# Exchange of the x staging buffers, earlier reloads for the next sample and the stage-2 tail, and a fully unrolled sample schedule

A Trainium2 kernel in raw Bass, reviewed for correctness before it was run.

## The reference

~~~python
import numpy as np
import jax
import jax.numpy as jnp
def _softmax(x, axis=-1):
    return jax.nn.softmax(x, axis=axis)
def _gelu(x):
    return jax.nn.gelu(x, approximate=True)
def _silu(x):
    return jax.nn.silu(x)
def _sigmoid(x):
    return jax.nn.sigmoid(x)
def _layernorm(x, axis=-1, eps=1e-5):
    m = jnp.mean(x, axis=axis, keepdims=True)
    v = jnp.var(x, axis=axis, keepdims=True)
    return (x - m) / jnp.sqrt(v + eps)
def _scatter_add(tgt, idx, src, axis=0):
    return tgt.at[idx].add(src)
def _segment_sum(src, seg, n):
    return jax.ops.segment_sum(src, seg, n)
kernel_name = 'mk_conv_seq_d1_conv_nchw128_f49940'
def setup_inputs(seed: int = 0):
    np.random.seed(seed)
    _w = jnp.asarray
    def _rec_inputs():
        import jax
        import jax.numpy as jnp
        _gk = jax.random.key(seed)
        x = -8.015e-05 + 0.9999 * jax.random.normal(jax.random.fold_in(_gk, 1), (16, 128, 160, 160), jnp.float32)
        return x
    x = _rec_inputs()
    def _L0_conv_setup():
        import jax, jax.numpy as jnp
        import numpy as np
        B, C, H, W = (16, 128, 160, 160)
        C2 = C // 2
        KS1 = [3, 5]
        KS2 = [7, 9, 11]
        DIL2 = 3
        def _dwconv(x, w, b, dilation):
            k = w.shape[-1]
            pad = dilation * (k // 2)
            y = jax.lax.conv_general_dilated(x, w, window_strides=(1, 1), padding=[(pad, pad), (pad, pad)], rhs_dilation=(dilation, dilation), dimension_numbers=('NCHW', 'OIHW', 'NCHW'), feature_group_count=x.shape[1])
            return y + b[None, :, None, None]
        def _route(x, att_w, att_b, conv_ws, conv_bs, dilation):
            pooled = x.mean(axis=(2, 3))
            logits = pooled @ att_w.T + att_b
            weights = jax.nn.softmax(logits, axis=1)
            idx = jnp.argmax(weights, axis=1)
            outs = jnp.stack([_dwconv(x, w, b, dilation) for w, b in zip(conv_ws, conv_bs)], axis=1)
            sel = jnp.take_along_axis(outs, idx[:, None, None, None, None], axis=1)[:, 0]
            return sel
        key = jax.random.key(seed)
        ks = jax.random.split(key, 20)
        s = 0.05
        inp = {'x': jax.random.normal(ks[0], (B, C, H, W), jnp.float32)}
        inp['proj_w'] = jax.random.normal(ks[1], (C2, C), jnp.float32) * s
        for i, k in enumerate(KS1):
            inp[f'dw1_w{k}'] = jax.random.normal(ks[2 + i], (C2, 1, k, k), jnp.float32) * s
            inp[f'dw1_b{k}'] = jnp.zeros((C2,), jnp.float32)
        for i, k in enumerate(KS2):
            inp[f'dw2_w{k}'] = jax.random.normal(ks[5 + i], (C2, 1, k, k), jnp.float32) * s
            inp[f'dw2_b{k}'] = jnp.zeros((C2,), jnp.float32)
        inp['att1_w'] = jax.random.normal(ks[9], (len(KS1), C2), jnp.float32) * s
        inp['att1_b'] = jnp.zeros((len(KS1),), jnp.float32)
        inp['att2_w'] = jax.random.normal(ks[10], (len(KS2), C2), jnp.float32) * s
        inp['att2_b'] = jnp.zeros((len(KS2),), jnp.float32)
        inp['sp_w'] = jax.random.normal(ks[11], (2, 2, 7, 7), jnp.float32) * s
        inp['sp_b'] = jnp.zeros((2,), jnp.float32)
        return inp
    _L0_conv_all = _L0_conv_setup()
    _L0_conv_in = {k: v for k, v in _L0_conv_all.items() if k in ('proj_w', 'dw1_w3', 'dw1_b3', 'dw1_w5', 'dw1_b5', 'dw2_w7', 'dw2_b7', 'dw2_w9', 'dw2_b9', 'dw2_w11', 'dw2_b11', 'att1_w', 'att1_b', 'att2_w', 'att2_b', 'sp_w', 'sp_b', )}
    del _L0_conv_all
    return {
        "x": x,
        "L0_conv_proj_w": _L0_conv_in["proj_w"],
        "L0_conv_dw1_w3": _L0_conv_in["dw1_w3"],
        "L0_conv_dw1_b3": _L0_conv_in["dw1_b3"],
        "L0_conv_dw1_w5": _L0_conv_in["dw1_w5"],
        "L0_conv_dw1_b5": _L0_conv_in["dw1_b5"],
        "L0_conv_dw2_w7": _L0_conv_in["dw2_w7"],
        "L0_conv_dw2_b7": _L0_conv_in["dw2_b7"],
        "L0_conv_dw2_w9": _L0_conv_in["dw2_w9"],
        "L0_conv_dw2_b9": _L0_conv_in["dw2_b9"],
        "L0_conv_dw2_w11": _L0_conv_in["dw2_w11"],
        "L0_conv_dw2_b11": _L0_conv_in["dw2_b11"],
        "L0_conv_att1_w": _L0_conv_in["att1_w"],
        "L0_conv_att1_b": _L0_conv_in["att1_b"],
        "L0_conv_att2_w": _L0_conv_in["att2_w"],
        "L0_conv_att2_b": _L0_conv_in["att2_b"],
        "L0_conv_sp_w": _L0_conv_in["sp_w"],
        "L0_conv_sp_b": _L0_conv_in["sp_b"],
    }
def reference(x, L0_conv_proj_w, L0_conv_dw1_w3, L0_conv_dw1_b3, L0_conv_dw1_w5, L0_conv_dw1_b5, L0_conv_dw2_w7, L0_conv_dw2_b7, L0_conv_dw2_w9, L0_conv_dw2_b9, L0_conv_dw2_w11, L0_conv_dw2_b11, L0_conv_att1_w, L0_conv_att1_b, L0_conv_att2_w, L0_conv_att2_b, L0_conv_sp_w, L0_conv_sp_b):
    import jax
    import jax.numpy as jnp
    def _L0_conv_ref(x, proj_w, dw1_w3, dw1_b3, dw1_w5, dw1_b5, dw2_w7, dw2_b7, dw2_w9, dw2_b9, dw2_w11, dw2_b11, att1_w, att1_b, att2_w, att2_b, sp_w, sp_b):
        import jax, jax.numpy as jnp
        import numpy as np
        B, C, H, W = (16, 128, 160, 160)
        C2 = C // 2
        KS1 = [3, 5]
        KS2 = [7, 9, 11]
        DIL2 = 3
        def _dwconv(x, w, b, dilation):
            k = w.shape[-1]
            pad = dilation * (k // 2)
            y = jax.lax.conv_general_dilated(x, w, window_strides=(1, 1), padding=[(pad, pad), (pad, pad)], rhs_dilation=(dilation, dilation), dimension_numbers=('NCHW', 'OIHW', 'NCHW'), feature_group_count=x.shape[1])
            return y + b[None, :, None, None]
        def _route(x, att_w, att_b, conv_ws, conv_bs, dilation):
            pooled = x.mean(axis=(2, 3))
            logits = pooled @ att_w.T + att_b
            weights = jax.nn.softmax(logits, axis=1)
            idx = jnp.argmax(weights, axis=1)
            outs = jnp.stack([_dwconv(x, w, b, dilation) for w, b in zip(conv_ws, conv_bs)], axis=1)
            sel = jnp.take_along_axis(outs, idx[:, None, None, None, None], axis=1)[:, 0]
            return sel
        x_proj = jnp.einsum('bchw,oc->bohw', x, proj_w)
        att1 = _route(x_proj, att1_w, att1_b, [dw1_w3, dw1_w5], [dw1_b3, dw1_b5], 1)
        att2 = _route(att1, att2_w, att2_b, [dw2_w7, dw2_w9, dw2_w11], [dw2_b7, dw2_b9, dw2_b11], DIL2)
        out = jnp.concatenate([att1, att2], axis=1)
        avg_att = out.mean(axis=1, keepdims=True)
        max_att = out.max(axis=1, keepdims=True)
        att = jnp.concatenate([avg_att, max_att], axis=1)
        att = jax.lax.conv_general_dilated(att, sp_w, (1, 1), [(3, 3), (3, 3)], dimension_numbers=('NCHW', 'OIHW', 'NCHW'))
        att = jax.nn.sigmoid(att + sp_b[None, :, None, None])
        gate = att[:, 0:1] + att[:, 1:2]
        return out * gate + x
    def _gn(v, G=32, eps=1e-5):
        B_, C_, H_, W_ = v.shape
        g = v.reshape(B_, G, C_ // G, H_, W_)
        m = jnp.mean(g, axis=(2, 3, 4), keepdims=True)
        s = jnp.var(g, axis=(2, 3, 4), keepdims=True)
        return ((g - m) / jnp.sqrt(s + eps)).reshape(v.shape)
    def _ln_c(v, eps=1e-6):
        m = jnp.mean(v, axis=1, keepdims=True)
        s = jnp.var(v, axis=1, keepdims=True)
        return (v - m) / jnp.sqrt(s + eps)
    def _ln_t(v, eps=1e-5):
        m = jnp.mean(v, axis=-1, keepdims=True)
        s = jnp.var(v, axis=-1, keepdims=True)
        return (v - m) / jnp.sqrt(s + eps)
    def _to_tokens(v):
        B_, C_, H_, W_ = v.shape
        return v.reshape(B_, C_, H_ * W_).transpose(0, 2, 1)
    def _from_tokens(t, like):
        B_, C_, H_, W_ = like.shape
        return t.transpose(0, 2, 1).reshape(B_, C_, H_, W_)
    x = _L0_conv_ref(x, L0_conv_proj_w, L0_conv_dw1_w3, L0_conv_dw1_b3, L0_conv_dw1_w5, L0_conv_dw1_b5, L0_conv_dw2_w7, L0_conv_dw2_b7, L0_conv_dw2_w9, L0_conv_dw2_b9, L0_conv_dw2_w11, L0_conv_dw2_b11, L0_conv_att1_w, L0_conv_att1_b, L0_conv_att2_w, L0_conv_att2_b, L0_conv_sp_w, L0_conv_sp_b)
    return x
_drawn_inputs = setup_inputs
def setup_inputs(seed=0):
    import zlib
    import numpy as np
    out = dict(_drawn_inputs(seed))
    spreads = {'L0_conv_dw1_b3': (0.0, 0.1),
     'L0_conv_dw1_b5': (0.0, 0.1),
     'L0_conv_dw2_b7': (0.0, 0.1),
     'L0_conv_dw2_b9': (0.0, 0.1),
     'L0_conv_dw2_b11': (0.0, 0.1),
     'L0_conv_att1_b': (0.0, 0.1),
     'L0_conv_att2_b': (0.0, 0.1),
     'L0_conv_sp_b': (0.0, 0.8)}
    factors = {'L0_conv_sp_w': 8.0}
    for name, (base, spread) in spreads.items():
        noise = np.random.default_rng([zlib.crc32(name.encode()), seed]).standard_normal(out[name].shape)
        drawn = base * np.exp(spread * noise) if base else spread * noise
        out[name] = jnp.asarray(drawn.astype(out[name].dtype))
    for name, factor in factors.items():
        out[name] = (out[name] * factor).astype(out[name].dtype)
    return out
~~~

## The kernel before

This version passed the check below.

Parts that the change does not touch are left out, as marked.

~~~python
from contextlib import ExitStack
import concourse.bass as bass
from concourse import mybir
ALU = mybir.AluOpType
ACT = mybir.ActivationFunctionType
AX = mybir.AxisListType
F32 = mybir.dt.float32
I32 = mybir.dt.int32
H = W = 160
PIX = H * W
C, C2 = 128, 64
K1 = (3, 5)
K2 = (7, 9, 11)
Q1 = 4
RIN1, ROUT1 = 32, 28
NB1 = 6
T1 = W // Q1
TO1 = T1 + 1
N1 = NB1 * TO1
J1 = 11
WB1 = 8 * RIN1
G = 4
NG = C2 // G
WH = W // 2
FW = 16
NF = WH // FW
NFS = NB1 * NF
XCR = 3
MAPS_AFTER = 8
RR, CC = 6, 10
PB = RR * CC
BR, BK = 9, 6
NPHS = (5, 4)
SL = 270
SLO = 243
TY, TJ = 23, 20
WS2 = 360
SHIFTS = ((0, 0), (-1, 0), (1, 0), (0, 1), (-1, 1), (1, 1))
NT = 27
# ... lines 40 to 43 left out
SPB = 40
W1B = 5
MEAN_STEPS, ROUTE_STEPS = 17, 30
EARLY = 6
STEPS2 = 9 * NU2
AFTER = {pair: [] for pair in range(C2 // 2)}
# ... lines 50 to 54 left out
AFTER_LAST = {pair: [] for pair in range(C2 // 2)}
AFTER_LAST[0] = [("gt", 0), ("f1", 0)]
for _c in range((STEPS2 + 1) // 2):
    AFTER_LAST[1 + _c].append(("f2", _c))
for _u in range(1, NU1):
    AFTER_LAST[2 * _u].append(("f1", _u))
def conv_block(nc, x, proj_w, w1, b1, w2, b2, att1_w, att1_b, att2_w, att2_b, sp_w, sp_b, out):
    B = x.shape[0]
    ctx = ExitStack()
    with ctx:
        def sb(name, shape, dt=F32):
            return ctx.enter_context(nc.sbuf_tensor(name, shape, dt))
        def sem(name):
            return ctx.enter_context(nc.semaphore(name))
        def dram(name, shape, dt=F32):
            return nc.dram_tensor(name, shape, dt).ap()
        pad1_d = dram("pad1_d", (2 * C2 * J1, 64))
        padsp_d = dram("padsp_d", (28, 128))
        band1_d = dram("band1_d", (RIN1, 2, C2, J1 * 32))
        bandsp_d = dram("bandsp_d", (48, 28, 64))
        tab2_d = dram("tab2_d", (3, C2, TJ, TY * CC))
        w2_d = dram("w2_d", (3, 64, C2, WS2))
        bias_d = dram("bias_d", (2, C2))
        nat_d = dram("nat_d", (B, H, W, C2))
        strip_d = dram("strip_d", (3, BK, 54, 30 * C2))
        map1_d = dram("map1_d", (B, 2, 168, W))
        map2_d = dram("map2_d", (B, 2, 168, W))
        gate_d = dram("gate_d", (B, 168, W))
        X = sb("X", [128, NB1, TO1, C2])
        L = sb("L", [128, SL * C2])
        RX = sb("RX", [128, 15680])
        RA, RE, RO, RS = RX[:, 0:5120], RX[:, 5120:10240], RX[:, 10240:15360], RX[:, 15360:15680]
        Xf = X[:, :, :, :].rearrange("p b t c -> p (b t c)")
        xbuf = [t.rearrange("p (i w) -> p i w", w=W) for t in (RE, RO, Xf[:, 10496:15616])]
        XBUF, XNTH, XPER = (0, 1, 2, 0, 1, 0), (1, 1, 1, 2, 2, 3), (3, 2, 1)
        xsb = [xbuf[q] for q in XBUF]
        w2t = [RA[:, 720 * j:720 * j + 720].rearrange("p (c z) -> p c z", c=2) for j in range(4)]
        binf = [RA[:, 2880 + 1080 * q:2880 + 1080 * q + 1080] for q in range(2)]
        xc = [RA[:, 512 * q:512 * q + 512] for q in range(XCR)]
        Mt = RA[0:NT, 1536:3696].rearrange("p (m z) -> p m z", m=2)
        nat1 = RA[:, 1536:2496]
        m1 = RA[:, 3696:4336].rearrange("p (b w) -> p b w", b=4)
        XE = Xf[:, 2624:10144]
        at = [[t[0:PX1, 1280 * q:1280 * q + 1280].rearrange("p (r j c) -> p r j c", r=2, j=10) for q in range(2)] for t in (RA, XE)]
        pr = [[t[0:PX1, 2560 + 1280 * q:2560 + 1280 * q + 1280] for q in range(2)] for t in (RA, XE)]
        xf = [RE[:, 0:ROWS2 * W], RO[:, 0:ROWS2 * W]]
        MM = sb("MM", [128, 1464])
        w1t = [t.rearrange("p (c z) -> p c z", c=2) for t in [RE[:, 2880 + 704 * j:2880 + 704 * j + 704] for j in range(3)]
               + [MM[:, 704 * j:704 * j + 704] for j in range(2)]]
        xa = [[t[:, 800 * q:800 * q + 800] for q in range(3)] for t in (RX[:, 13120:15520], XE[:, 5120:7520])]
        sg = RO[64:64 + SPB, 0:1280].rearrange("p (o n) -> p o n", o=2)
        Gt = RO[0:NT, 0:1080]
        Gp = RO[0:NT, 1080:2232].rearrange("p (f z) -> p f z", f=9)
        Lc = L[:, :].rearrange("p (n c) -> p n c", c=C2)
        ident = sb("ident", [128, 128])
        wsp = sb("wsp", [128, 7, 128])
        minc = sb("minc", [128, 4, W + 6])
        M1 = MM[:, 0:492].rearrange("p (m z) -> p m z", m=2)
        M2 = MM[:, 492:978].rearrange("p (m z) -> p m z", m=2)
        M2a = MM[:, 978:1464].rearrange("p (m z) -> p m z", m=2)
        mask = sb("mask", [32, 18])
        G1 = sb("G1", [PX1, NU1, 2, 10])
        G2s = sb("G2s", [128, SL])
        wn1 = sb("wn1", [C2, 34])
        projt = sb("projt", [C, C2])
        a1t = sb("a1t", [C2, 2])
# ... lines 121 to 125 left out
        bias1 = sb("bias1", [128, C2])
        part = sb("part", [128, NB1, 6])
        stats = sb("stats", [128, 5, 5])
        psx = sb("psx", [C2, 5, 5])
# ... lines 130 to 142 left out
        psA = [ctx.enter_context(nc.psum_tensor(f"psA{i}", [128, 512], F32)) for i in range(2)]
        psB = [ctx.enter_context(nc.psum_tensor(f"psB{i}", [128, 512], F32)) for i in range(2)]
        psC = [ctx.enter_context(nc.psum_tensor(f"psC{i}", [128, 512], F32)) for i in range(4)]
# ... lines 146 to 163 left out
        x_zeroed = sem("x_zeroed")
        x_summed = sem("x_summed")
        proj_mm = sem("proj_mm")
        xc_ready = sem("xc_ready")
        turn_mm = sem("turn_mm")
# ... lines 169 to 180 left out
        w1_ready = sem("w1_ready")
        conv1_mm = sem("conv1_mm")
        conv1_evac = sem("conv1_evac")
        red1_steps = sem("red1_steps")
# ... lines 185 to 189 left out
        w2_loaded = [sem(f"w2_loaded{i}") for i in range(4)]
        w2_doubled = sem("w2_doubled")
        bin_ready = sem("bin_ready")
        conv2_mm = sem("conv2_mm")
# ... lines 194 to 214 left out
        xf_loaded = [sem(f"xf_loaded{i}") for i in range(2)]
        out2_stored = [sem(f"out2_stored{i}") for i in range(2)]
        at_loaded = [sem(f"at_loaded{i}") for i in range(2)]
        xa_loaded = [sem(f"xa_loaded{i}") for i in range(3)]
# ... lines 219 to 224 left out
        out1_stored = [sem(f"out1_stored{i}") for i in range(3)]
        X2 = (32 + 32 + 16, 32 + 32)
        NZ = 12
        ST1, SST, LND, MP2 = 16 * 24, 16 * 18, 16 * 24, 16 * 12
        def wait(eng, s, value):
            if isinstance(value, int) and value <= 0:
                return
            eng.wait_ge(s, value)
        def wait_alone(eng, s, value):
            if isinstance(value, int) and value <= 0:
                return
            eng.wait_ge(s, value)
            eng.sem_inc(waits_met)
        def repeat(eng, lo, hi, body, written=0):
            for i in range(lo, min(lo + written, hi)):
                body(i)
            if lo + written < hi:
                with eng.Fori(lo + written, hi) as i:
                    body(i)
        class Turn:
            def __init__(self, s):
                fixed = isinstance(s, int)
                self.s, self.m, self.n, self.k = s, s - 2, s - 3, s - 1
                self.new = not fixed or s < B
                self.two = not fixed or 2 <= s <= B + 1
                self.one = not fixed or 3 <= s <= B + 1
                if fixed and s == B + 1:
                    self.n = B - 1
                self.also = fixed and s == B
                self.after = AFTER_LAST if fixed and s == B + 1 else AFTER
                self.conv2 = not fixed or 1 <= s <= B
                self.next = not fixed or s + 1 < B
                self.first = 1 if fixed and s <= 1 else 0
                self.early = self.two and self.new
        def samples(eng, body):
            for s in range(4):
                body(Turn(s))
            with eng.Fori(4, B - 1) as s:
                body(Turn(s))
            for s in range(B - 1, B + 2):
                body(Turn(s))
        def neg_step(ap, count):
            return bass.AP(ap.tensor, ap.offset, [list(ap.ap[0]), [-1, count]])
        def view(ap, offset, dims):
            return bass.AP(ap.tensor, ap.offset + offset, [list(ap.ap[0])] + [list(d) for d in dims])
        def wait_x(eng, s, b):
            eng.wait_ge(x_loaded[XBUF[b]], 16 * (XPER[XBUF[b]] * s + XNTH[b]))
        def w1_count(s, pair):
            return 16 * ((7 if pair % W1B < 2 else 6) * s + pair // W1B + 1)
        def begin_of(n):
            return 0 if isinstance(n, int) and n >= B - 2 else EARLY
        def place(n, u):
            return 1 if u < EARLY or (isinstance(n, int) and n >= B - 3) else 0
        def among(lo, hi, ring, q):
            return sum(1 for u in range(lo, hi) if u % ring == q)
        def before(n, ring, q):
            full = 1 if isinstance(n, int) and n == B - 1 else 0
            return among(EARLY, NU1, ring, q) * (n - full) + full * among(0, NU1, ring, q)
        def is_early(n, u):
            return u < begin_of(n)
        def at_wait(eng, n, u):
            q = u % 2
            if is_early(n, u):
                eng.wait_ge(early_at[q], 16 * (among(0, EARLY, 2, q) * n + u // 2 + 1))
            else:
                eng.wait_ge(at_loaded[q], 16 * (before(n, 2, q) + among(begin_of(n), u + 1, 2, q)))
        def xa_wait(eng, n, u):
            q = u % 3
            if is_early(n, u):
                eng.wait_ge(early_xa[q], 32 * (among(0, EARLY, 3, q) * n + u // 3 + 1))
            else:
                eng.wait_ge(xa_loaded[q], 32 * (before(n, 3, q) + among(begin_of(n), u + 1, 3, q)))
        def xf_count(m, u):
            return X2[u % 2] * m + (32 * (u // 2 + 1) if u < 4 else 80)
        def row_groups(r):
            return ((0, 48), (48, 6 if r == 0 else 5))
        block = ctx.enter_context(nc.Block())
        @block.sync
        def _(sp):
            sp.dma_start(xbuf[2][:, :, :], x[0, :, 2 * ROUT1 - 2:2 * ROUT1 + 30, :]).then_inc(x_loaded[2], 16)
            with nc.allow_non_contiguous_dma(reason="small weights, once"):
                o = 0
                for n, w in enumerate((*w1, *w2)):
# ... lines 308 to 363 left out
            def load_maps(m):
                wait_alone(sp, map2_stored, MP2 * (m + 1))
                wait_alone(sp, sp_mm, 2 * m)
                for k in range(2):
                    sp.dma_start(minc[64 * k:64 * k + 48, :, 3:3 + W],
                                 bass.AP(map2_d.tensor, m * (2 * 168 * W) + k * 168 * W, [[W, 48], [SPB * W, 4], [1, W]])
                                 ).then_inc(min_loaded, 16)
            def load_xf(m, u):
                for par in range(2 if u < 4 else 1):
                    n = min(ROWS2, H - 36 * u - 18 * par)
# ... lines 374 to 376 left out
            def store_xf(m, u):
                sp.wait_ge(f2_add, 45 * m + 9 * (u + 1))
                for par in range(2 if u < 4 else 1):
                    n = min(ROWS2, H - 36 * u - 18 * par)
                    sp.dma_start(out[m, C2:C, 36 * u + 18 * par:36 * u + 18 * par + n, :].rearrange("c h w -> c (h w)"),
                                 xf[u % 2][64 * par:64 * par + 64, 0:n * W]).then_inc(out2_stored[u % 2], 16)
            def load_gate(m):
                wait_alone(sp, gate_sum, m + 1)
# ... lines 385 to 398 left out
            def store_att1(s):
                wait_alone(sp, conv1_evac, 32 * (s + 1))
                for b in range(NB1):
                    n = min(ROUT1, H - ROUT1 * b)
                    for k in range(Q1):
# ... lines 404 to 426 left out
            def early_pieces(m):
                for u in range(EARLY):
                    if u + 2 < EARLY:
                        wait_alone(sp, pr_ready, 16 * m + u + 1)
                        early_load_at(m, u + 2)
                    early_store(m, u)
                    if u >= 1 and u + 2 < EARLY:
                        q = (u + 2) % 3
                        wait_alone(sp, early_stored[q], 32 * (among(0, EARLY, 3, q) * m + (u - 1) // 3 + 1))
                        early_load_xa(m, u + 2)
            def make_strips(s):
                wait_alone(sp, landed, LND * s)
                if isinstance(s, int) and s == 0:
                    sp.wait_ge(s_zeroed, 16 * NZ)
                for p in range(3):
                    for p0, n in row_groups(p):
                        d0 = p * BK * 54 * 1920 + p0 * 1920
                        f0 = s * (PIX * C2) + (p + 3 * p0) * W * C2
                        for do, fo, strips, run in ((54 * 1920, 15 * C2, 4, 1920), (15 * C2, 0, 1, 960), (5 * 54 * 1920, 135 * C2, 1, 1600)):
                            mid = [[54 * 1920, strips]] if strips > 1 else []
                            mid2 = [[1920, strips]] if strips > 1 else []
                            sp.dma_start(bass.AP(strip_d.tensor, d0 + do, [[1920, n]] + mid + [[1, run]]),
                                         bass.AP(nat_d.tensor, f0 + fo, [[3 * W * C2, n]] + mid2 + [[1, run]])).then_inc(strip_stored, 16)
            def load_g1(m):
                wait_alone(sp, pr_ready, 16 * m)
                sp.dma_start(G1[:, :, :, :].rearrange("p u r j -> p (u r) j"),
                             bass.AP(gate_d.tensor, m * (168 * W), [[10, PX1], [800, 32], [1, 10]])).then_inc(g1_loaded, 16)
            def turn(t):
                s, m = t.s, t.m
                if t.two:
                    store_map2(m)
                    load_maps(m)
                    load_gate(m)
                    load_xf(m, 0)
                    wait_alone(sp, g2_mm, m + 1)
                    load_xf(m, 1)
                    if not t.new and not t.conv2:
                        load_g1(m)
                    if t.conv2:
                        wait_alone(sp, strip_stored, SST * s)
                    for u in range(NU2):
                        store_xf(m, u)
                        if t.conv2:
                            land(s - 1, u)
                        if u < 3:
                            wait_alone(sp, out2_stored[u % 2], xf_count(m, u))
                            load_xf(m, u + 2)
                    if t.conv2:
                        land(s - 1, 5)
                elif t.conv2:
                    sp.wait_ge(s_ones, 1)
                    wait_alone(sp, strip_stored, SST * s)
                    for bc in range(BK):
                        land(s - 1, bc)
                if t.new:
                    store_att1(s)
                if t.two and (t.new or t.conv2):
                    load_g1(m)
                if t.new:
                    wait_alone(sp, att1_stored, ST1 * (s + 1))
                    wait_alone(sp, red1_steps, s + 1)
                    if t.early:
                        begin_early(m)
                    if t.next:
                        load_x2(s + 1)
                    if t.early:
                        early_pieces(m)
                    make_strips(s)
            samples(sp, turn)
            for q in range(2):
                sp.wait_ge(out2_stored[q], X2[q] * B)
            sp.wait_ge(s_tables, 16 * 36)
            sp.wait_ge(g1_loaded, 16 * B)
            for q in range(3):
                sp.wait_ge(early_stored[q], 32 * among(0, EARLY, 3, q) * (B - 2))
        @block.gpsimd
        def _(pool):
            nc.gpsimd.memset(L[0:C2, 13800:17280], 0.0)
            nc.gpsimd.memset(RA[0:C2, 0:4664], 0.0).then_inc(s_memset, 1)
            nc.gpsimd.memset(minc[:, :, :], 0.0)
            nc.gpsimd.memset(RE[:, 0:2 * W], 0.0).then_inc(x_zeroed, 1)
            nc.gpsimd.memset(ident[:, :], 0.0).then_inc(ident_zero, 1)
            nc.gpsimd.memset(wsp[:, :, :], 0.0)
            nc.gpsimd.memset(mask[:, :], 1.0)
            nc.gpsimd.memset(G2s[:, :], 1.0).then_inc(s_memset, 1)
            pool.wait_ge(ident_zero, 1)
            nc.gpsimd.affine_select(ident[:, :], ident[:, :], [[-1, 128]], ALU.not_equal, 1.0, base=0,
                                    channel_multiplier=1).then_inc(ident_ready, 1)
            pool.wait_ge(s_memset, 2)
            nc.gpsimd.affine_select(mask[:, 16:18], mask[:, 16:18], [[0, 2]], ALU.is_ge, 0.0, base=23,
                                    channel_multiplier=-1).then_inc(s_memset, 1)
            pool.wait_ge(s_memset, 3)
            pool.wait_ge(ident_ready, 1)
            pool.wait_ge(x_zeroed, 1)
            def free_x(s, b):
                if b == 0:
                    wait_alone(pool, conv1_mm, 32 * s)
                    wait_alone(pool, out2_stored[0], X2[0] * (s - 2))
                elif b == 1:
                    wait_alone(pool, out2_stored[1], X2[1] * (s - 2))
                    for q in range(3):
                        wait_alone(pool, out1_stored[q], 32 * before(s - 3, 3, q))
                else:
                    done = {3: 1, 4: 2, 5: 4}[b]
                    wait_alone(pool, x_summed, NB1 * s + done)
                    wait_alone(pool, proj_mm, NF * (NB1 * s + done))
            def load_x(s, b):
                free_x(s, b)
                lo, hi = max(0, ROUT1 * b - 2), min(H, ROUT1 * b + 30)
                i0 = lo - (ROUT1 * b - 2)
                pool.dma_start(xsb[b][:, i0:i0 + hi - lo, :], x[s, :, lo:hi, :]).then_inc(x_loaded[XBUF[b]], 16)
            def zero_rows(s, b):
                free_x(s, b)
                rows = slice(0, 2) if b == 0 else slice(H - (ROUT1 * b - 2), RIN1)
                nc.gpsimd.memset(xsb[b][:, rows, :], 0.0).then_inc(x_zeroed, 1)
                wait_alone(pool, x_zeroed, 2 * s + (1 if b == 0 else 2))
            load_x(0, 0)
            load_x(0, 1)
            def zero(dst, parts, times, n):
                pool.dma_start(dst, view(minc[0:parts, :, :], 0, [[0, times], [1, n]])).then_inc(s_zeroed, 16)
            sd = strip_d.tensor
            for half in range(2):
                zero(bass.AP(sd, 480 * half, [[1920, 54], [BK * 54 * 1920, 3], [1, 480]]), 54, 3, 480)
            zero(bass.AP(sd, 5 * 54 * 1920 + 1600, [[1920, 54], [BK * 54 * 1920, 3], [1, 320]]), 54, 3, 320)
            for p in range(1, 3):
                zero(bass.AP(sd, ((p * BK + 1) * 54 + 53) * 1920, [[54 * 1920, 4], [480, 4], [1, 480]]), 4, 4, 480)
            zero(bass.AP(sd, (BK * 54 + 53) * 1920 + 960, [[BK * 54 * 1920, 2], [480, 2], [1, 480]]), 2, 2, 480)
            zero(bass.AP(sd, ((BK + 5) * 54 + 53) * 1920, [[BK * 54 * 1920, 2], [400, 4], [1, 400]]), 2, 4, 400)
            for md in (map1_d, map2_d):
                zero(bass.AP(md.tensor, 0, [[168 * W, 2 * B], [240, 2], [1, 240]]), 2 * B, 2, 240)
                zero(bass.AP(md.tensor, 163 * W, [[168 * W, 2 * B], [400, 2], [1, 400]]), 2 * B, 2, 400)
            zero(bass.AP(gate_d.tensor, 160 * W, [[168 * W, B], [640, 2], [1, 640]]), B, 2, 640)
            def set_ones():
                pool.wait_ge(tab2_stored, 16)
                nc.gpsimd.memset(L[:, :], 1.0).then_inc(s_ones, 1)
                pool.wait_ge(s_ones, 1)
            def double_w2(k, h, j):
                wait_alone(pool, w2_loaded[j], 16 * (k * 8 + h + 1))
                nc.gpsimd.tensor_copy(w2t[j][64:128, :, :], w2t[j][0:64, :, :]).then_inc(w2_doubled, 1)
            def store_map1(s):
                wait_alone(pool, nat1_ready, s + 1)
# ... lines 568 to 585 left out
            def begin1(t, n):
# ... lines 587 to 593 left out
                else:
                    wait_alone(pool, map1_stored, 64 * s)
                    wait_alone(pool, turn_mm, NFS * (s + 1))
                    wait_alone(pool, x_summed, NB1 * (s + 1))
                    wait_alone(pool, min_steps, 3 * (m + 1))
                for u in range(u0, u0 + 2):
                    load_at(n, u)
                for u in range(u0, u0 + 2):
                    wait_alone(pool, out1_stored[u % 3], 32 * before(n, 3, u % 3))
                    load_xa(n, u)
            def piece1(n, u):
                if u < NU1 - 2:
                    wait_alone(pool, pr_ready, 16 * n + u + 1)
                    load_at(n, u + 2)
                    q = (u + 2) % 3
                    wait_alone(pool, out1_stored[q], 32 * (before(n, 3, q) + among(begin_of(n), u + 2, 3, q)))
                    load_xa(n, u + 2)
                store_xa(n, u)
            def turn(t):
                s, n, k = t.s, t.n, t.k
                if t.new:
                    for b in range(3, NB1):
                        if b == NB1 - 1:
                            zero_rows(s, b)
                        load_x(s, b)
                if isinstance(s, int) and s == 0:
                    set_ones()
                if t.one:
                    begin1(t, n)
                    for u in range(begin_of(n), NU1):
                        piece1(n, u)
                if t.also:
                    begin1(t, n + 1)
                if t.conv2:
                    for j in range(4):
                        double_w2(k, 0, j)
                    wait_alone(pool, w2_doubled, 32 * k + 4)
                if t.next:
                    zero_rows(s + 1, 0)
                    load_x(s + 1, 0)
                    load_x(s + 1, 1)
                if t.also:
                    for g in range(NG):
                        piece1(n + 1, g)
                        if g < NG - 2:
                            for p in range(2):
                                double_w2(k, (g + 2) // 2, 2 * (g % 2) + p)
                elif t.conv2:
                    def pairs(h):
                        for j in range(4):
                            double_w2(k, h, j)
                    repeat(pool, 1, 8, pairs)
                if t.conv2:
                    wait_alone(pool, w2_doubled, 32 * (k + 1))
                if t.new:
                    store_map1(s)
            samples(pool, turn)
            for q in range(3):
                pool.wait_ge(out1_stored[q], 32 * (before(B - 1, 3, q) + among(0, NU1, 3, q)))
            pool.wait_ge(map1_stored, 64 * B)
            pool.wait_ge(s_zeroed, 16 * NZ)
        @block.scalar
        def _(act):
            act.wait_ge(s_pad, 1)
            act.dma_start(pad1_d.rearrange("(v c j) z -> c v (j z)", v=2, c=C2),
                          pad1.rearrange("p v j z -> p v (j z)")).then_inc(pad1_stored, 16)
            act.wait_ge(s_pad, 3)
            act.dma_start(padsp_d.rearrange("(a r) z -> a r z", a=1), padsp).then_inc(pads_stored, 16)
            for r in range(PB, 64):
                act.dma_start(w2_d[:, r, :, :].rearrange("v c z -> c v z"), btile).then_inc(pads_stored, 16)
            act.wait_ge(s_pad, 4)
            act.dma_start(tab2_d.rearrange("v c j z -> c v (j z)"), tab2.rearrange("p v j y u -> p v (j y u)")).then_inc(tab2_stored, 16)
            def drain(s, f, n):
                act.wait_ge(proj_mm, n + 1)
                wait(act, turn_mm, n - XCR + 1)
                nc.scalar.activation(xc[f % XCR], psA[f % 2][:, :], ACT.Identity).then_inc(xc_ready, 1)
            def evac_proj(s, f, n):
                b, k = divmod(f, NF)
                act.wait_ge(turn_mm, n + 1)
                dst = X[:, b, 0:T1, :].rearrange("p (v t) c -> p t v c", v=2)[:, 4 * k:4 * k + 4, :, :]
                nc.scalar.activation(dst, psB[f % 2][:, :].rearrange("p (t v c) -> p t v c", t=4, v=2),
                                     ACT.Identity).then_inc(proj_evac, 1)
            def project(s):
# ... lines 677 to 682 left out
                for f in range(1, NFS):
                    if f == NF + 1:
                        for q in range(3):
                            wait_alone(act, early_stored[q], 32 * among(0, EARLY, 3, q) * (s - 2))
                    if f == 4 * NF + 1:
                        wait_alone(act, x_summed, NB1 * s + 3)
                    drain(s, f, n0 + f)
                    evac_proj(s, f - 1, n0 + f - 1)
# ... lines 691 to 708 left out
            def sigmoids(m):
                wait_alone(act, out2_stored[1], X2[1] * m)
                wait_alone(act, x_summed, NB1 * min(m + 3, B) if isinstance(m, int) else NB1 * (m + 3))
                for hf in range(2):
                    act.wait_ge(sp_mm, 2 * m + hf + 1)
# ... lines 714 to 732 left out
            def turn(t):
                s, m, n, k = t.s, t.m, t.n, t.k
                if t.new:
                    project(s)
                if t.two:
                    sigmoids(m)
                if t.new:
                    wait_alone(act, conv1_evac, 32 * s)
                    wait_alone(act, idx_ready, s + 1)
# ... lines 742 to 753 left out
                for g in range(NG):
                    if t.new:
                        for pair in (2 * g, 2 * g + 1):
                            wait_alone(act, conv1_mm, s * 32 + pair + 1)
                            if pair + W1B < 32:
                                load_w1(pair + W1B, v1)
# ... lines 760 to 764 left out
                    if g == NG - 2 and t.conv2:
# ... lines 766 to 770 left out
                        if isinstance(s, int) and s == 1:
                            act.wait_ge(s_tables, 16 * 36)
                        last = 2 if t.new else 1
                        v2 = act.value_load(idx[0:1, last:last + 1], min_val=0, max_val=2)
                        act.sem_inc(idx_taken)
# ... lines 776 to 794 left out
        def _(pe):
            pe.wait_ge(s_wnat, 16 * 21)
            def project(s, b, k):
                n = (s * NB1 + b) * NF + k
                if k == 0:
                    wait_x(pe, s, b)
                    if b == 0 or b == NB1 - 1:
                        pe.wait_ge(x_zeroed, 2 * s + (1 if b == 0 else 2))
                wait(pe, xc_ready, n - 1)
                for v in range(2):
                    w0 = v * WH + FW * k
                    o = psA[(b + k) % 2][64 * v:64 * v + 64, :].rearrange("p (w i) -> p i w", i=RIN1)
                    ins = nc.tensor.matmul(o, projt[:, :], xsb[b][:, :, w0:w0 + FW], start=True, stop=True)
                ins.then_inc(proj_mm, 1)
            def turn_x(s, b, k):
                f = b * NF + k
                n = s * NFS + f
                pe.wait_ge(xc_ready, n + 1)
# ... lines 813 to 826 left out
            def project_all(t):
# ... lines 828 to 830 left out
                wait_alone(pe, conv1_evac, 32 * s)
                fills = [(b, k) for b in range(NB1) for k in range(NF)]
                project(s, *fills[0])
                wait_alone(pe, f2_add, 45 * t.m)
# ... lines 835 to 856 left out
            def conv1(s, pair):
# ... lines 858 to 860 left out
                for ch in range(2):
# ... lines 862 to 865 left out
                    ins = nc.tensor.matmul(o[:, :, 1:1 + T1], w[:, ch, 224:352], rhs, start=False, stop=True,
                                           skip_group_check=True)
                ins.then_inc(conv1_mm, 1)
            def spatial(m, hf):
                if isinstance(m, int) and m == 0:
# ... lines 871 to 905 left out
            def conv2(k, g, q, h):
                wait_alone(pe, bin_ready, 16 * k + g + 1)
                src = binf[q].rearrange("p (c f k b) -> p c f k b", c=G, f=5, k=BK)
                for p in range(2):
                    wait_alone(pe, w2_doubled, 32 * k + 4 * h + 2 * q + p + 1)
                    wait_alone(pe, conv2_evac, k * 32 + 2 * g + p - 1)
                    for ch in range(2):
# ... lines 913 to 926 left out
            def turn(t):
                s, m, n, k = t.s, t.m, t.n, t.k
                if t.new:
                    project_all(t)
                    route(t)
# ... lines 932 to 942 left out
                for pair in range(C2 // 2):
                    if t.new:
                        conv1(s, pair)
                    for what, u in t.after[pair]:
# ... lines 947 to 963 left out
                if t.conv2:
# ... lines 965 to 970 left out
                    if t.also:
                        wait_alone(pe, f2_add, 45 * (m + 1))
                        for g in range(NG):
                            conv2(k, g, g % 2, g // 2)
                            finish1(n + 1, g, pr[1][g % 2])
                    elif t.early:
                        def groups_and_pieces(h):
                            for q in range(2):
# ... lines 979 to 989 left out
        def _(dve):
# ... lines 991 to 1024 left out
            def take_x(s, b):
                wait_x(dve, s, b)
                own = slice(2, 2 + (ROUT1 if b < NB1 - 1 else H - ROUT1 * (NB1 - 1)))
                xs = xsb[b]
                if b == 0 or b == NB1 - 1:
                    dve.wait_ge(x_zeroed, 2 * s + (1 if b == 0 else 2))
                    r0, i0 = (1, 2) if b == 0 else (3, 20)
# ... lines 1032 to 1035 left out
                nc.vector.tensor_reduce(part[:, b, 4:6], xs[:, own, W - 2:W].rearrange("p i w -> p w i"), AX.X, ALU.add)
                nc.vector.tensor_reduce(part[:, b, 0:1], xs[:, own, :], AX.XY, ALU.add).then_inc(x_summed, 1)
            def stats_total(s):
                dve.wait_ge(x_summed, NB1 * (s + 1))
                nc.vector.tensor_reduce(stats[:, 0, 1:5], part[:, :, 2:6].rearrange("p b k -> p k b"), AX.X, ALU.add)
                nc.vector.tensor_reduce(stats[:, 0, 0:1], part[:, :, 0], AX.X, ALU.add).then_inc(stats_ready, 1)
# ... lines 1042 to 1100 left out
            def spread1(s):
                dve.wait_ge(red1_steps, s + 1)
                wait_alone(dve, map1_stored, 64 * s)
                for m in range(2):
                    a = M1[:, m, :].rearrange("p (b t) -> p b t", t=TO1)
                    d = nat1[64 + 32 * m:64 + 32 * m + ROUT1, :].rearrange("p (b t k) -> p b t k", b=NB1, k=Q1)
                    for k in range(Q1):
                        t0 = 1 if k < 2 else 0
# ... lines 1109 to 1215 left out
            def turn(t):
                s, m, n, k = t.s, t.m, t.n, t.k
                if t.two:
                    spread2(m)
                if t.new:
                    for b in range(2, NB1 - 1):
                        take_x(s, b)
                if t.two:
                    combine(m)
                if t.new:
                    take_x(s, NB1 - 1)
                    stats_total(s)
                    route_means(s)
                    route_indices(s)
                if t.two:
                    sum_gate(m)
                if t.one and (t.new or t.conv2):
                    wait_alone(dve, g1_loaded, 16 * (n + 1))
                    for u in range(begin_of(n), begin_of(n) + 2):
                        gate1(n, u)
                for pair in range(C2 // 2):
                    for what, u in t.after[pair]:
# ... lines 1238 to 1241 left out
                        if what != "f1" and t.two:
                            if what == "gt":
                                spread_gate(m)
                                take_gate(m)
                                gate2(m, 0)
                                if not t.new and not t.conv2:
                                    wait_alone(dve, g1_loaded, 16 * (n + 1))
                                    for v in range(2):
                                        gate1(n, v)
                                gate2(m, 1)
                            else:
                                finish2(m, u)
                if t.new:
                    reduce1(s)
                if t.next:
                    take_x(s + 1, 0)
                    take_x(s + 1, 1)
                if t.also:
# ... lines 1260 to 1268 left out
                    reduce2_rest(k)
                elif t.early:
                    for mm in range(2):
                        reduce2(k, 0, mm)
# ... lines 1273 to 1284 left out
                    join2(k, 2)
                elif t.conv2:
                    for mm in range(2):
                        reduce2(k, 0, mm)
                    reduce2_rest(k)
                if t.new:
                    if isinstance(s, int) and s == 0:
                        dve.wait_ge(s_zeroed, 16 * NZ)
# ... lines 1293 to 1296 left out
_INS = ['x', 'L0_conv_proj_w', 'L0_conv_dw1_w3', 'L0_conv_dw1_b3', 'L0_conv_dw1_w5', 'L0_conv_dw1_b5',
        'L0_conv_dw2_w7', 'L0_conv_dw2_b7', 'L0_conv_dw2_w9', 'L0_conv_dw2_b9', 'L0_conv_dw2_w11', 'L0_conv_dw2_b11',
        'L0_conv_att1_w', 'L0_conv_att1_b', 'L0_conv_att2_w', 'L0_conv_att2_b', 'L0_conv_sp_w', 'L0_conv_sp_b']
def kernel(**inputs):
    import numpy as _np
    import concourse.bacc as _bacc
    from concourse import mybir as _mybir
    from concourse.bass_utils import run_bass_kernel_spmd as _run
    nc = _bacc.Bacc("TRN2", target_bir_lowering=False, num_devices=1)
    arrays, a = {}, {}
    for name in _INS:
        v = _np.ascontiguousarray(inputs[name])
        arrays[f"in_{name}_dram"] = v
        a[name.replace("L0_conv_", "")] = nc.dram_tensor(f"in_{name}_dram", v.shape, _mybir.dt.from_np(v.dtype),
                                                         kind="ExternalInput").ap()
    x = a["x"]
    out = nc.dram_tensor("out_0_dram", tuple(inputs["x"].shape), F32, kind="ExternalOutput").ap()
# ... lines 1314 to 1319 left out
~~~

## The change

The change exchanges the regions that hold x row blocks 0, 3, 5 and 1, 4, so that block 0 of the next sample no longer waits for the conv1 weights held in `RE`. Pool can then zero and load that block before the first stage-2 weight doublings, and the sync queue can fetch the first `xf` piece before the gate. The free conditions in `free_x` are exchanged to match, and new waits guard the earlier `xf` load. The sample loop becomes a plain Python loop, so every turn is specialised at build time.

~~~diff
--- before.py
+++ after.py
@@ -84,9 +84,9 @@
         L = sb("L", [128, SL * C2])
         RX = sb("RX", [128, 15680])
         RA, RE, RO, RS = RX[:, 0:5120], RX[:, 5120:10240], RX[:, 10240:15360], RX[:, 15360:15680]
         Xf = X[:, :, :, :].rearrange("p b t c -> p (b t c)")
-        xbuf = [t.rearrange("p (i w) -> p i w", w=W) for t in (RE, RO, Xf[:, 10496:15616])]
+        xbuf = [t.rearrange("p (i w) -> p i w", w=W) for t in (RO, RE, Xf[:, 10496:15616])]
         XBUF, XNTH, XPER = (0, 1, 2, 0, 1, 0), (1, 1, 1, 2, 2, 3), (3, 2, 1)
         xsb = [xbuf[q] for q in XBUF]
         w2t = [RA[:, 720 * j:720 * j + 720].rearrange("p (c z) -> p c z", c=2) for j in range(4)]
         binf = [RA[:, 2880 + 1080 * q:2880 + 1080 * q + 1080] for q in range(2)]
@@ -256,13 +256,9 @@
                 self.next = not fixed or s + 1 < B
                 self.first = 1 if fixed and s <= 1 else 0
                 self.early = self.two and self.new
         def samples(eng, body):
-            for s in range(4):
-                body(Turn(s))
-            with eng.Fori(4, B - 1) as s:
-                body(Turn(s))
-            for s in range(B - 1, B + 2):
+            for s in range(B + 2):
                 body(Turn(s))
         def neg_step(ap, count):
             return bass.AP(ap.tensor, ap.offset, [list(ap.ap[0]), [-1, count]])
         def view(ap, offset, dims):
@@ -455,10 +451,13 @@
                 s, m = t.s, t.m
                 if t.two:
                     store_map2(m)
                     load_maps(m)
+                    if t.new:
+                        wait_alone(sp, x_summed, NB1 * s + NB1 - 1)
+                        wait_alone(sp, proj_mm, NF * (NB1 * s + NB1 - 1))
+                    load_xf(m, 0)
                     load_gate(m)
-                    load_xf(m, 0)
                     wait_alone(sp, g2_mm, m + 1)
                     load_xf(m, 1)
                     if not t.new and not t.conv2:
                         load_g1(m)
@@ -519,14 +518,14 @@
             pool.wait_ge(ident_ready, 1)
             pool.wait_ge(x_zeroed, 1)
             def free_x(s, b):
                 if b == 0:
-                    wait_alone(pool, conv1_mm, 32 * s)
-                    wait_alone(pool, out2_stored[0], X2[0] * (s - 2))
-                elif b == 1:
                     wait_alone(pool, out2_stored[1], X2[1] * (s - 2))
                     for q in range(3):
                         wait_alone(pool, out1_stored[q], 32 * before(s - 3, 3, q))
+                elif b == 1:
+                    wait_alone(pool, conv1_mm, 32 * s)
+                    wait_alone(pool, out2_stored[0], X2[0] * (s - 2))
                 else:
                     done = {3: 1, 4: 2, 5: 4}[b]
                     wait_alone(pool, x_summed, NB1 * s + done)
                     wait_alone(pool, proj_mm, NF * (NB1 * s + done))
@@ -623,15 +622,16 @@
                     for u in range(begin_of(n), NU1):
                         piece1(n, u)
                 if t.also:
                     begin1(t, n + 1)
+                if t.next:
+                    wait_alone(pool, w2_doubled, 32 * k)
+                    zero_rows(s + 1, 0)
+                    load_x(s + 1, 0)
                 if t.conv2:
                     for j in range(4):
                         double_w2(k, 0, j)
-                    wait_alone(pool, w2_doubled, 32 * k + 4)
                 if t.next:
-                    zero_rows(s + 1, 0)
-                    load_x(s + 1, 0)
                     load_x(s + 1, 1)
                 if t.also:
                     for g in range(NG):
                         piece1(n + 1, g)
~~~

## The check

The check is the build for the chip, then a run in the instruction-level simulator with its race detector on. The run must end, and the outputs must be finite and agree with the reference within bounds. The ways it can end:

A. it passes
B. a data race: two accesses to the same memory (SBUF, PSUM or DRAM) that nothing orders, a PSUM bank conflict among them
C. a semaphore race: a wait that different increments can meet, or an increment or clear that is not ordered with a wait and can change what the wait sees
D. deadlock or hang: instructions wait on each other for ever, whether the build finds the cycle, the simulator stops, or the run times out
E. NaN or inf turns up in an output or on the way
F. wrong values: finite, but they differ from the reference by more than the check allows
G. a read of memory that was never written or still holds another tile's data, or an access out of bounds
H. the build refuses the kernel: no space, an operand or instruction that the hardware rules do not allow, or a check of the builder such as low-precision accumulation
I. the chip stops the program with an error

## The review, before the run

**Block 0 of sample 0 (least trust).** `xbuf` now starts `(RO, RE, ...)` and `XBUF[0] = 0`, so `xsb[0]` is `RO`. Block 0 covers image rows -2 to 29, and its two top rows must be zero padding.

For s = 0, `load_x` computes lo = 0, hi = 30, i0 = 2. The DMA therefore fills buffer rows 2..31 only. Rows 0 and 1, which are `RO[:, 0:320]`, must come from the start-up memset.

That memset is outside the diff and still reads `nc.gpsimd.memset(RE[:, 0:2 * W], 0.0).then_inc(x_zeroed, 1)`. It clears the top of `RE`, which is now block 1. `load_x(0, 1)` then overwrites that region with image rows 26..57.

`zero_rows(s + 1, 0)` uses `xsb[b]` and follows the exchange, but it first serves sample 1. Nothing visible writes `RO[:, 0:320]` before block 0 of sample 0 is projected. Hidden set-up code is unlikely to help: the earlier version filled all of `RO` with `load_x(0, 1)` at the start, so set-up could not also have lived there.

The reader is `project(0, 0, k)`. Its waits pass: `x_loaded[0]` reaches 16, and `x_zeroed` reaches 1 from the memset of the wrong region. The moving operand `xsb[b][:, :, w0:w0 + FW]` spans all 32 rows. Each half writes 16 × 32 = 512 columns, of which 16 × 2 = 32 come from unwritten rows.

Never-written SBUF holds NaN in the simulator, so those columns of `psA` become NaN. `drain` copies them to `xc`, and they go on through the turn into `X` and conv1. This happens in the first matmuls of the first sample. `take_x` sums only `own`, which starts at row 2, so the routing sums do not meet the padding.

**`free_x` exchange.** `RO` holds `xf[1]`, `xa`, `sg`, `Gt` and `Gp`; block 0 now waits on `out2_stored[1]` and `out1_stored`. `RE` holds `xf[0]` and three `w1t` slots; block 1 now waits on `conv1_mm` and `out2_stored[0]`. Both match. Reuse inside a sample (`{3: 1, 4: 2, 5: 4}`) depends only on `XBUF` and still holds.

**Early `load_xf(m, 0)`.** It writes `RE[:, 0:2880]`. The last x block in `RE` is now block 4. The waits `x_summed >= 6s + 5` and `proj_mm >= 5(6s + 5)` cover both of its readers. The `w1t` slots start at `RE` column 2880, so they do not overlap.

**`load_xf(m, 1)` against block 5, now in `RO`.** It still follows `g2_mm`, which PE issues after the projections. The DVE gate work comes after `take_x(s, NB1 - 1)`. `sigmoids` waits for `x_summed = 6(s + 1)` before it writes `sg`, and ACT has drained every projection by then. Safe.

**Pool order and deadlock.** Block 0 of s + 1 needs the `f2` stores of sample m and the stage-1 stores of earlier samples. PE runs that work in the pair loop before `conv2`, so none of it needs the doublings that now come later. Block 1 keeps its `conv1_mm` wait after the doublings. `wait_alone(pool, w2_doubled, 32 * k)` is already met at the end of the previous turn. No cycle appears.

**Counts.** `x_zeroed` still rises twice per sample. `x_loaded` still rises 3, 2 and 1 times per sample for the three buffers.

**Unrolling.** For s = 4..14, n is 1..11, below the thresholds B-3 = 13 and B-2 = 14 in `place` and `begin_of`. `also` needs s = 16, and `min(m + 3, B)` is unchanged. The specialised turns match the old loop body. Program size grows, which leaves a small build risk.

The cause is a never-written read. Because the simulator supplies NaN for such bytes, the expected first symptom is a non-finite value on the way, with an explicit uninitialised-read report the close alternative.

A 2%, B 5%, C 1%, D 2%, E 50%, F 2%, G 36%, H 2%, I 0%.

Forecast: E.

## The result

The version read memory that it had not written, or went out of bounds.

~~~text
RuntimeError: Attempt to read data for sbuf tensor RX (id: 8) accessed memory that's partially uninitialized
~~~

## The repair

A later version passed the same check. Against the failing version:

~~~diff
--- before.py
+++ after.py
@@ -497,34 +497,36 @@
             sp.wait_ge(s_tables, 16 * 36)
             sp.wait_ge(g1_loaded, 16 * B)
             for q in range(3):
                 sp.wait_ge(early_stored[q], 32 * among(0, EARLY, 3, q) * (B - 2))
         @block.gpsimd
         def _(pool):
             nc.gpsimd.memset(L[0:C2, 13800:17280], 0.0)
             nc.gpsimd.memset(RA[0:C2, 0:4664], 0.0).then_inc(s_memset, 1)
             nc.gpsimd.memset(minc[:, :, :], 0.0)
-            nc.gpsimd.memset(RE[:, 0:2 * W], 0.0).then_inc(x_zeroed, 1)
+            nc.gpsimd.memset(RO[:, 0:2 * W], 0.0).then_inc(x_zeroed, 1)
             nc.gpsimd.memset(ident[:, :], 0.0).then_inc(ident_zero, 1)
             nc.gpsimd.memset(wsp[:, :, :], 0.0)
             nc.gpsimd.memset(mask[:, :], 1.0)
             nc.gpsimd.memset(G2s[:, :], 1.0).then_inc(s_memset, 1)
             pool.wait_ge(ident_zero, 1)
             nc.gpsimd.affine_select(ident[:, :], ident[:, :], [[-1, 128]], ALU.not_equal, 1.0, base=0,
                                     channel_multiplier=1).then_inc(ident_ready, 1)
             pool.wait_ge(s_memset, 2)
             nc.gpsimd.affine_select(mask[:, 16:18], mask[:, 16:18], [[0, 2]], ALU.is_ge, 0.0, base=23,
                                     channel_multiplier=-1).then_inc(s_memset, 1)
             pool.wait_ge(s_memset, 3)
             pool.wait_ge(ident_ready, 1)
             pool.wait_ge(x_zeroed, 1)
             def free_x(s, b):
                 if b == 0:
+                    wait_alone(pool, x_summed, NB1 * s)
+                    wait_alone(pool, proj_mm, NF * NB1 * s)
                     wait_alone(pool, out2_stored[1], X2[1] * (s - 2))
                     for q in range(3):
                         wait_alone(pool, out1_stored[q], 32 * before(s - 3, 3, q))
                 elif b == 1:
                     wait_alone(pool, conv1_mm, 32 * s)
                     wait_alone(pool, out2_stored[0], X2[0] * (s - 2))
                 else:
                     done = {3: 1, 4: 2, 5: 4}[b]
                     wait_alone(pool, x_summed, NB1 * s + done)
~~~

## Which parts matter

Each of these was run through the same check:

- only the part of the repair at lines 506 to 506 (from `nc.gpsimd.memset(RE[:, 0:2 * W], 0.0).then_inc(x_zeroed, 1)`) of the failing version: failed with a data race ("RaceCondition: Single-core race (core 0) / WRITE(RX) without proper synchronization with prior op WRITE(RX) that updates x_loaded0 to 48, but this WRITE only waited on x_loaded0 >= 32. The prior op is SDMA packets on SWDGE queue 0 (qPoolDynamic) engines 0,1,2,3,4,5,6,7,8,9,10,11,12,13,14,15 (#16 on engine 0). / Prior Instruction I-3384 :  PL DMACopy out=[dt.float32@RX_set+10240:[[15680, 128], [1, 3520]]] in=[dt.float32@in_x_dram_set+22080:[[25600, 128], [1, 3520]]] queue=qPoolDynamic mode=Copy oob_is_err=True cce_op=AluOpType.bypass single_packet=False a")
- only the part of the repair at lines 522 to 522 (from `wait_alone(pool, out2_stored[1], X2[1] * (s - 2))`) of the failing version: read memory that it had not written, or went out of bounds, as before

## Why

Two faults came with the exchange of `RE` and `RO` in `xbuf`. The first gave the message shown. The second appeared only when the first was repaired by itself.

**The unwritten read.** `xsb[0]` is now `RO`, that is `RX[:, 10240:15360]`. For sample 0, `load_x(0, 0)` has lo = 0, hi = 30 and i0 = 2, so the DMA fills rows 2 to 31.

Rows 0 and 1, `RO[:, 0:320]`, depended on the start-up memset. That line still named `RE[:, 0:2 * W]`, which is now the top of block 1 and is overwritten by `load_x(0, 1)`. The semaphore `x_zeroed` reached 1 all the same, so readers were let through.

`project` reads `xsb[b][:, :, w0:w0 + FW]` over all 32 rows, two of them never written. The tool reported RX "partially uninitialized". It names no instruction, so `project` as the first reader is inferred from the code.

**The race.** Blocks 0, 3 and 5 share buffer 0. Before the change, the next sample's block 0 waited on `conv1_mm, 32 * s`. PE issues conv1 after that sample's projections, and ACT loads its weights after the routing index, which rests on all six sums. That wait therefore also covered block 5 of the preceding sample.

The change moved that wait to block 1. Block 0 of sample 1 was left with `X2[1] * (s - 2)` = -64 and `before(-2, ...)`, which cannot be positive. `wait_alone` drops such values. `32 * k` is -32 at turn 0 and drops too. So Pool issues `load_x(0, 5)` and then, with no wait on it, `zero_rows(1, 0)` and `load_x(1, 0)` into the same region.

The message from the partial run fits. The earlier write has source offset 22080 = 138 × 160, length 3520 = 22 × 160 and destination RX+10240: block 5 of sample 0, which takes `x_loaded0` to 48. Pool's last knowledge of that semaphore came from `x_summed` >= 4 and `proj_mm` >= 20 in `free_x(0, 5)`. They mean that block 3 was summed and projected, for which DVE and PE waited on 16 × 2 = 32.

By the same arithmetic sample 2 is exposed, since both values are again at most 0 (not seen in a run). From sample 3, `out2_stored[1]` asks for stores made in the turn of the preceding sample, after DVE took its block 5.

**The repair.** `memset(RO[:, 0:2 * W], 0.0)` writes the bytes that are read; it cures the first fault. The two added waits, `x_summed, NB1 * s` and `proj_mm, NF * NB1 * s`, ask for 6 and 30 at s = 1. The sixth sum follows DVE's wait for 48, so the old DMA has landed, and both readers of block 5 are done. That is a real ordering.

The part runs decide that both are needed. The memset alone fails with the race; the waits alone fail as before. The repair leaves the unrolled loop, the early `load_xf` with its waits and the new Pool order unchanged, and that version passed.

**Not settled.** The race text is cut before it names the second write. Each new wait was not run without the other.

## On a chip

Both faults could do harm: by the code, the top padding rows of sample 0 would hold whatever SBUF contained, which would enter the convolution instead of zeros. The unordered write could leave block 5 partly replaced by sample 1's rows, or sample 1's block 0 by late bytes of block 5; the DMA page of the Trainium skill says that only the full semaphore count means the data has landed. Neither was run on a chip.

## The review in hindsight

The review named the cause of the message: the memset of `RE` and rows 0 and 1 of `RO`. Its reader, `project`, fits the code, though the message names none. It chose E with 50% against G with 36%, assuming that NaN would be seen downstream. The simulator refused the read itself. The review's own words "a never-written read" describe G.

It missed the second fault. The step that went wrong is "**`free_x` exchange.** ... Both match." It matched each region against its late users, `xf`, `xa`, `sg` and `w1t`, and treated reuse of x blocks only "inside a sample". It did not ask which x block occupies buffer 0 just before the next sample's block 0.

`XBUF = (0, 1, 2, 0, 1, 0)` gives the answer, block 5, and for sample 1 only the old `conv1_mm` wait covered it.

The values for s = 1 would have shown the gap: `X2[1] * (s - 2)` is -64 and `before(s - 3, 3, q)` is not positive, so `free_x(1, 0)` waits for nothing. The review traced the padding for sample 0, but put no numbers for samples 1 and 2 into the exchanged waits.

## What to carry to other kernels

When two buffers change places, follow every use of the old names, start-up memsets included: a semaphore raised by a memset of the wrong region lets the reader through. For each wait that moves, list everything it ordered, the previous occupant of the same buffer among them, and not only the users its formula names. Evaluate the new waits for the first few trips: a helper that skips values of zero or less leaves those trips without the ordering of that wait. A repair of the first reported fault can uncover a second one, as the run with the memset alone did.
